# A change to a kernel

A Trainium2 kernel in raw Bass. Each change is traced through the code before it is run; then its result is given, and at the end why.

## The inputs

The reference program's inputs, by name, type and shape:

~~~text
L0_attn_emb: float32 [8, 512, 256]
L0_attn_W1: float32 [256, 256]
L0_attn_W2: float32 [256, 256]
L0_attn_W3: float32 [256, 256]
L0_attn_Wo: float32 [256, 256]
L0_ffn_gate_w: float32 [2, 256]
L0_ffn_w1: float32 [2, 256, 1024]
L0_ffn_b1: float32 [2, 1024]
L0_ffn_w2: float32 [2, 1024, 256]
L0_ffn_b2: float32 [2, 256]
L0_ffn_sw1: float32 [256, 1024]
L0_ffn_sb1: float32 [1024]
L0_ffn_sw2: float32 [1024, 256]
L0_ffn_sb2: float32 [256]
L1_attn_Wq: float32 [256, 1024]
L1_attn_Wk: float32 [256, 256]
L1_attn_Wv: float32 [256, 256]
L1_attn_Wo: float32 [1024, 256]
L1_ffn_w_gate: float32 [704, 256]
L1_ffn_w_up: float32 [704, 256]
L1_ffn_w_down: float32 [256, 704]
~~~

## The kernel

This version passes the check below. Parts that the changes do not touch are left out, as marked.

~~~python
import concourse.bass as bass
from concourse import mybir
from contextlib import ExitStack
F32 = mybir.dt.float32
F32R = mybir.dt.float32r
ALU = mybir.AluOpType
ACT = mybir.ActivationFunctionType
AX = mybir.AxisListType
UPTO = 6
P = 128
NBATCH, SEQ, D = 8, 512, 256
TT = SEQ // P
KD = D // P
HID = 1024
HJ = HID // P
NEXP = 3
STEPS = NEXP * HJ
LAG = 2
NH = LAG + 1
EPS = 1e-5
INTER, BLK = 704, 16
RW = 88
CH = INTER // 2
KI = [(0, 128), (128, 128), (256, 128), (384, 128), (512, 96), (608, 96)]
XB, HB, WB = TT * D // BLK, INTER // BLK, INTER // RW * D // BLK
STEP = 2.0 ** 22
H1, KV1, D1 = 16, 4, 64
QT1 = SEQ // P
S1 = H1 * QT1
TL1 = 9
WQKV = (H1 + 2 * KV1) * D1
FLAT1 = KV1 + H1 // 2
H0, D0 = 8, 32
# ... lines 34 to 40 stand in the diff
        n *= d
    flat = arena[:, start:start + n]
    if len(dims) == 1:
        return flat
    names = "abcd"[:len(dims)]
    return flat.rearrange(f"p ({' '.join(names)}) -> p {' '.join(names)}", **dict(zip(names, dims)))
class Layout:
    def __init__(self, arena, start, end):
        self.arena, self.at, self.end = arena, start, end
    def take(self, *dims):
        n = 1
        for d in dims:
            n *= d
        view = arena_view(self.arena, self.at, *dims)
        self.at += n
        assert self.at <= self.end, (self.at, self.end)
        return view
def macaron(nc, emb, l0, ffn0, l1, ffn1, tables, out):
    with ExitStack() as ctx:
        def sb(name, shape, dt):
            return ctx.enter_context(nc.sbuf_tensor(name, shape, dt))
        x = sb("x", [P, NBATCH * TT, D], F32)
        ident = sb("ident", [P, P], F32)
        half_neg = sb("half_neg", [P, TT], F32)
        ln_stats = sb("ln_stats", [P, TT, 6], F32)
# ... lines 66 to 72 left out
        R_ELEMS, F_ELEMS = 32128, 12416
        rounded = sb("rounded", [P, R_ELEMS], F32R)
        plain = sb("plain", [P, F_ELEMS], F32)
        psum = ctx.enter_context(nc.psum_tensor("psum", [P, 8, 512], F32))
        common = {n: ctx.enter_context(nc.semaphore(n)) for n in ("consts", "x_in", "out")}
        LN_SEMS = "ln_stat ln_mv ln_var ln_rstd xn"
        def ln_moments(dve, S, b):
            for t in range(TT):
                last = nc.vector.bn_stats(ln_stats[:, t, :], x[:, b * TT + t, :])
            last.then_inc(S["ln_stat"], 1)
            dve.wait_ge(S["ln_stat"], b + 1)
            nc.vector.tensor_copy(ln_mean[:, :], ln_stats[:, :, 1])
            for t in range(TT):
                last = nc.vector.bn_aggr(ln_mv[:, t, :], ln_stats[:, t, :])
            last.then_inc(S["ln_mv"], 1)
            dve.wait_ge(S["ln_mv"], b + 1)
            nc.vector.tensor_scalar(ln_var[:, :], ln_mv[:, :, 1], EPS, None, ALU.add).then_inc(S["ln_var"], 1)
        def ln_normalise(dve, S, b, xn, xn_free):
            dve.wait_ge(S["ln_rstd"], b + 1)
            xn_free(dve, b)
            for t in range(TT):
                last = nc.vector.tensor_scalar(xn[:, t, :], x[:, b * TT + t, :], ln_mv[:, t, 0:1],
                                               ln_rstd[:, t:t + 1], ALU.subtract, ALU.mult)
            last.then_inc(S["xn"], 1)
        def ln_vector(dve, S, b, xn, xn_free):
            ln_moments(dve, S, b)
            ln_normalise(dve, S, b, xn, xn_free)
# ... lines 100 to 102 left out
        def matmul3(out_, w_hi, w_lo, v_hi, v_lo, start, stop):
            nc.tensor.matmul(out_, w_hi, v_hi, start=start, stop=False)
            nc.tensor.matmul(out_, w_hi, v_lo, start=False, stop=False)
            return nc.tensor.matmul(out_, w_lo, v_hi, start=False, stop=stop)
        class Routed:
            R = Layout(rounded, 0, R_ELEMS)
            F = Layout(plain, 0, F_ELEMS)
# ... lines 110 to 112 left out
            xT_hi, xT_lo = R.take(KD, SEQ), R.take(KD, SEQ)
            h_hi, h_lo = R.take(NH, SEQ), R.take(NH, SEQ)
            raw = F.take(2, KD * HID)
            rows = F.take(P)
            xn = F.take(TT, D)
# ... lines 118 to 122 left out
            xT_ps = psum[:, 4:6, :]
            yT_ps = psum[:, 6:8, :].rearrange("p a (t d) -> p (a t) d", d=D)
            SEMS = ("rows raw0 raw1 w_hi w_lo cols gate_d gate_hi gate_lo " + LN_SEMS +
                    " xT_ps xT_hi xT_lo gate_ps mask h_ps h_masked h_hi h_lo l2 y_sb yT_ps x_new")
        NW = 2 * NEXP
        def routed_sync(sp, S):
# ... lines 129 to 136 left out
            for c in range(NW):
                e, second = c // 2, c % 2
                w = (w2 if second else w1)[e] if e < 2 else (sw2 if second else sw1)
                dst = Routed.raw[:, c % 2, :].rearrange("p (k n) -> p k n", n=D if second else HID)
# ... lines 141 to 143 left out
        def routed_weight(c):
            e = c // 2
            flat = (lambda v: v.rearrange("p a b -> p (a b)"))
# ... lines 147 to 149 left out
        def routed_scalar(act, S):
            R_ = Routed
            def xT_hi(b):
                act.wait_ge(S["xT_ps"], b + 1)
                act.wait_ge(S["h_ps"], STEPS * b)
                for k in range(KD):
                    nc.scalar.activation(R_.xT_hi[:, k, :], R_.xT_ps[:, k, :], ACT.Copy).then_inc(S["xT_hi"], 1)
# ... lines 157 to 160 left out
            def batch(b, final):
                for s in range(STEPS):
                    if s < 2 * HJ:
                        act.wait_ge(S["h_masked"], 2 * HJ * b + s + 1)
                        src = R_.h_masked[:, s % 2, :]
                    else:
                        act.wait_ge(S["h_ps"], STEPS * b + s + 1)
                        src = R_.h_ps[:, s % 2, :]
                    act.wait_ge(S["h_lo"], STEPS * b + max(s - 1, 0))
                    act.wait_ge(S["l2"], STEPS * b + max(s - NH + 1, 0))
                    nc.scalar.activation(R_.h_full[:, s % 2, :], src, ACT.Relu, bias=bias_t[:, s:s + 1])
                    nc.scalar.activation(R_.h_hi[:, s % NH, :], src, ACT.Relu,
                                         bias=bias_t[:, s:s + 1]).then_inc(S["h_hi"], 1)
                if not final:
                    xT_hi(b + 1)
                act.wait_ge(S["l2"], STEPS * (b + 1))
                act.wait_ge(S["yT_ps"], b)
                for k in range(KD):
                    nc.scalar.activation(R_.y_sb[:, k, :], R_.y_ps[:, k, :], ACT.Identity,
                                         bias=y_bias[:, k:k + 1], scale=0.5).then_inc(S["y_sb"], 1)
# ... lines 181 to 185 left out
            def batch(b):
                ln_gpsimd(pool, S, b)
# ... lines 188 to 190 left out
        def routed_vector(dve, S):
            R_ = Routed
# ... lines 193 to 211 left out
            def xn_free(eng, b):
                eng.wait_ge(S["xT_ps"], b)
            def xT_lo(b):
                for k in range(KD):
                    dve.wait_ge(S["xT_hi"], KD * b + k + 1)
                    nc.vector.tensor_tensor(R_.xT_lo[:, k, :], R_.xT_ps[:, k, :], R_.xT_hi[:, k, :].bitcast(F32),
                                            ALU.subtract).then_inc(S["xT_lo"], 1)
            ln_vector(dve, S, 0, R_.xn, xn_free)
            xT_lo(0)
            def batch(b, final):
# ... lines 222 to 241 left out
                for h in range(2):
                    xs = x[:, bass.ds(b * TT + 2 * h, 2), :]
                    nc.vector.tensor_tensor(xs, xs, R_.yT_ps[:, 2 * h:2 * h + 2, :],
                                            ALU.add).then_inc(S["x_new"], 1)
# ... lines 246 to 249 left out
        def routed_tensor(pe, S):
            R_ = Routed
            pe.wait_ge(S["rows"], 5 * 16)
            nc.tensor.transpose(psum[:, 0, 0:34], R_.rows[0:34, :], ident[0:34, 0:34]).then_inc(S["cols"], 1)
            def transpose_x(b):
                pe.wait_ge(S["xn"], b + 1)
                pe.wait_ge(S["mask"], b)
                for k in range(KD):
                    for t in range(TT):
                        last = nc.tensor.transpose(R_.xT_ps[:, k, t * P:(t + 1) * P],
                                                   R_.xn[:, t, k * P:(k + 1) * P], ident[:, :])
                last.then_inc(S["xT_ps"], 1)
            transpose_x(0)
            pe.wait_ge(S["gate_lo"], 1)
            pe.wait_ge(S["w_lo"], NW)
            def layer1(b, s):
# ... lines 266 to 272 left out
                for k in range(KD):
                    cols = slice(j * P, (j + 1) * P)
# ... lines 275 to 277 left out
            def layer2(b, s):
                e, j = s // HJ, s % HJ
                pe.wait_ge(S["h_lo"], STEPS * b + s + 1)
                for k in range(KD):
                    cols = slice(k * P, (k + 1) * P)
# ... lines 283 to 285 left out
            def batch(b, final):
                pe.wait_ge(S["xT_lo"], KD * (b + 1))
                for k in range(KD):
                    last = matmul3(R_.xT_ps[:, 0, :], R_.gate_hi[:, k, :], R_.gate_lo[:, k, :],
                                   R_.xT_hi[:, k, :], R_.xT_lo[:, k, :], k == 0, k == KD - 1)
                last.then_inc(S["gate_ps"], 1)
                for s in range(STEPS + LAG):
                    if s < STEPS:
                        layer1(b, s)
                    if s >= LAG:
                        layer2(b, s - LAG)
                    if s == 12 and not final:
                        transpose_x(b + 1)
                pe.wait_ge(S["y_sb"], KD * (b + 1))
                pe.wait_ge(S["x_new"], 2 * b)
                for t in range(TT):
                    for k in range(KD):
                        last = nc.tensor.transpose(R_.yT_ps[:, t, k * P:(k + 1) * P],
                                                   R_.y_sb[:, k, t * P:(t + 1) * P], ident[:, :])
                last.then_inc(S["yT_ps"], 1)
            batch(0, False)
            with pe.Fori(1, NBATCH - 1) as b:
                batch(b, False)
            batch(NBATCH - 1, True)
        class Attn0:
            R = Layout(rounded, 0, R_ELEMS)
            F = Layout(plain, 0, F_ELEMS)
            wqk_hi, wqk_lo = R.take(KD, 2 * D), R.take(KD, 2 * D)
            wv_hi, wv_lo = R.take(KD, D), R.take(KD, D)
# ... lines 315 to 320 stand in the diff
            pT_hi, pT_lo = R.take(QT0, SEQ), R.take(QT0, SEQ)
            on_hi, on_lo = R.take(QT0, D), R.take(QT0, D)
# ... lines 323 to 383 stand in the diff
                act.wait_ge(S["w_ps"], i + 1)
                nc.scalar.activation(dst, psum[:, i, :].rearrange("p (k n) -> p k n", k=KD),
                                     ACT.Copy).then_inc(S["w_hi"], 1)
            for j in range(QT0):
# ... lines 388 to 407 stand in the diff
                        h, i = divmod(e, QT0)
                        act.wait_ge(S["neg_max"], S0 * b + e + 1)
                        if i == 0:
                            act.wait_ge(S["pT_ps"], S0 * b + max(e - QT0, 0))
                        nc.scalar.activation(A.prob[:, h % 2, i, :], A.s_ps[:, e % 2, :], ACT.Exp,
                                             bias=A.neg_max[:, e:e + 1],
                                             accum_out=A.row_sum[:, i * H0 + h:i * H0 + h + 1]
                                             ).then_inc(S["prob"], 1)
                    if 0 <= t < S0:
                        act.wait_ge(S["pT_ps"], S0 * b + t + 1)
                        act.wait_ge(S["av"], S0 * b + max(t - QT0 + 1, 0))
                        nc.scalar.activation(A.pT_hi[:, t % QT0, :], A.pT_ps[:, t % 2, :],
                                             ACT.Copy).then_inc(S["pT_hi"], 1)
                    h, i = divmod(t - 2, QT0)
                    if i == QT0 - 1 and h >= 0:
                        act.wait_ge(S["av"], S0 * b + QT0 * (h + 1))
# ... lines 424 to 439 stand in the diff
            dve.wait_ge(S["zero"], 1)
            for e in range(2):
                for j in range(QT0):
                    for half in range(2):
                        for c2 in range(2):
                            src = A.raw[:, 3, e, :].rearrange("p (t c) -> p c t", c=8)[:, 2 * j + c2]
# ... lines 446 to 451 stand in the diff
                dve.wait_ge(S["w_hi"], i + 1)
                nc.vector.tensor_tensor(lo, psum[:, i, :].rearrange("p (k n) -> p k n", k=KD), hi.bitcast(F32),
                                        ALU.subtract).then_inc(S["w_lo"], 1)
            for j in range(QT0):
# ... lines 456 to 492 stand in the diff
                        dve.wait_ge(S["s_ps"], S0 * b + g + 1)
                        nc.vector.tensor_reduce(A.neg_max[:, g:g + 1], A.s_ps[:, g % 2, :], AX.X, ALU.max,
                                                negate=True).then_inc(S["neg_max"], 1)
                    if 0 <= t < S0:
                        dve.wait_ge(S["pT_hi"], S0 * b + t + 1)
# ... lines 498 to 532 stand in the diff
            for i in range(3):
                for k in range(KD):
                    for t in range(2):
                        last = nc.tensor.transpose(psum[:, i, k * D + t * P:k * D + (t + 1) * P],
                                                   A.raw[:, i, t, k * P:(k + 1) * P], ident[:, :])
                last.then_inc(S["w_ps"], 1)
            pe.wait_ge(S["sel"], 1)
            for j in range(QT0):
                for half in range(2):
                    for e in range(2):
                        last = nc.tensor.transpose(psum[:, 3 + j, half * D + e * P:half * D + (e + 1) * P],
# ... lines 544 to 578 stand in the diff
                        h, i = divmod(g, QT0)
                        pe.wait_ge(S["prob"], S0 * b + max(g - 1, 0))
                        nc.tensor.matmul(A.s_ps[:, g % 2, :], A.q[:, h, i * P:(i + 1) * P], A.k[:, h, :],
                                         start=True, stop=True).then_inc(S["s_ps"], 1)
                    if 0 <= t < S0:
                        h, i = divmod(t, QT0)
                        pe.wait_ge(S["prob"], S0 * b + QT0 * (h + 1))
                        pe.wait_ge(S["pT_lo"], S0 * b + max(t - 1, 0))
                        for j in range(QT0):
                            last = nc.tensor.transpose(A.pT_ps[:, t % 2, j * P:(j + 1) * P],
                                                       A.prob[:, h % 2, j, i * P:(i + 1) * P], ident[:, :])
                        last.then_inc(S["pT_ps"], 1)
                    if 0 <= a < S0:
                        h, i = divmod(a, QT0)
                        if i == 0:
                            pe.wait_ge(S["o_sb"], H0 * b + max(h - 1, 0))
                        pe.wait_ge(S["pT_lo"], S0 * b + a + 1)
                        for n, part in enumerate((A.pT_hi, A.pT_lo)):
# ... lines 597 to 622 stand in the diff
            wg_hi, wg_lo = R.take(KD, 2 * INTER), R.take(KD, 2 * INTER)
            wd_hi, wd_lo = R.take(len(KI), D), R.take(len(KI), D)
            xT_hi, xT_lo = R.take(TT, KD, P), R.take(TT, KD, P)
            hT_hi, hT_lo = R.take(2, len(KI) * P), R.take(2, len(KI) * P)
            xn = F.take(TT, D)
            x_abs = F.take(TT, D)
            xv = F.take(2, D)
            silu = F.take(2, INTER)
            h = F.take(2, INTER)
            h_abs = F.take(2, INTER)
            hv = F.take(2, INTER)
            x_amax, x_scale, x_inv = F.take(XB), F.take(XB), F.take(XB)
            x_back = F.take(XB)
            h_amax, h_scale, h_inv = F.take(HB), F.take(HB), F.take(HB)
            h_back = F.take(2, HB)
            W = Layout(plain, 0, F_ELEMS)
            raw_g, raw_u = W.take(INTER // RW, D), W.take(INTER // RW, D)
            raw_d = W.take(2, INTER)
            raw_abs = W.take(INTER // RW * D)
            w_amax, w_scale = W.take(WB), W.take(WB)
            w_inv, w_back = W.take(WB), W.take(WB)
            g_ps = psum[:, 0:4, 0:CH]
            hT_ps = psum[:, 4:6, :].rearrange("p a n -> p (a n)")
            y_ps = psum[:, 6, 0:D]
            xT_ps = psum[:, 7, 0:KD * P]
            SEMS = ("raw wq w_abs wv w_ps w_hi w_lo " + LN_SEMS + " xq x_abs xv xT_ps xT_hi xT_lo g_ps u_ps silu"
# ... lines 649 to 652 left out
        def quantise_scale(dve, sem, n, v, amax, scale, inv, back):
            nc.vector.tensor_reduce(amax, blocks(v), AX.X, ALU.max, apply_absolute_value=True).then_inc(sem, 1)
            dve.wait_ge(sem, n + 1)
            nc.vector.tensor_scalar(scale, amax, 1.0 / 6.0, 1e-12, ALU.mult, ALU.max).then_inc(sem, 1)
            dve.wait_ge(sem, n + 2)
            nc.vector.reciprocal(inv, scale).then_inc(sem, 1)
# ... lines 659 to 661 left out
            nc.vector.scalar_tensor_tensor(blocks(v), blocks(v), (1.0 - 2.0 ** -22) / STEP, wide, ALU.mult,
                                           ALU.mult).then_inc(sem, 1)
        def quantise_round(dve, sem, n, v, size):
            nc.vector.scalar_tensor_tensor(v, size, 1.5, v, ALU.max, ALU.add).then_inc(sem, 1)
            dve.wait_ge(sem, n + 5)
            nc.vector.scalar_tensor_tensor(v, size, 1.5, v, ALU.max, ALU.subtract).then_inc(sem, 1)
# ... lines 668 to 670 left out
        def fp4_weights():
            F_ = Fp4
            flat = (lambda v: v.rearrange("p a b -> p (a b)"))
            return [flat(F_.raw_g)[0:RW], flat(F_.raw_u)[0:RW], F_.raw_d[:, 0, :], F_.raw_d[:, 1, :]]
        def fp4_sync(sp, S):
            F_ = Fp4
            wg, wu, wd = ffn1
            sp.dma_start(F_.raw_g[0:RW], wg.rearrange("(t p) d -> p t d", p=RW)).then_inc(S["raw"], 16)
            sp.dma_start(F_.raw_u[0:RW], wu.rearrange("(t p) d -> p t d", p=RW)).then_inc(S["raw"], 16)
            sp.dma_start(F_.raw_d, wd.rearrange("(t p) n -> p t n", p=P)).then_inc(S["raw"], 16)
        def fp4_scalar(act, S):
            F_ = Fp4
# ... lines 683 to 686 left out
            for n in range(8):
                act.wait_ge(S["w_ps"], n + 1)
                nc.scalar.activation(fp4_wg(F_.wg_hi, n), psum[:, n, 0:CH], ACT.Copy).then_inc(S["w_hi"], 1)
            for n in range(3):
                act.wait_ge(S["w_ps"], 9 + n)
# ... lines 692 to 697 left out
            def xT_hi(g, slot):
                act.wait_ge(S["xT_ps"], g + 1)
                nc.scalar.activation(F_.xT_hi[:, slot], F_.xT_ps.rearrange("p (k n) -> p k n", k=KD),
                                     ACT.Copy).then_inc(S["xT_hi"], 1)
# ... lines 702 to 733 left out
        def fp4_wg(w, n):
            matrix, k, half = n // 4, n // 2 % 2, n % 2
            at = matrix * INTER + half * CH
            return w[:, k, at:at + CH]
        def fp4_gpsimd(pool, S):
            F_ = Fp4
# ... lines 740 to 757 left out
        def fp4_vector(dve, S):
            F_ = Fp4
# ... lines 760 to 781 left out
            def prepare_x(b):
                ln_vector(dve, S, b, F_.xn, lambda eng, b: None)
                dve.wait_ge(S["xn"], b + 1)
                xn = F_.xn.rearrange("p t d -> p (t d)")
# ... lines 786 to 788 left out
            def xT_lo(g, slot):
                dve.wait_ge(S["xT_hi"], g + 1)
                nc.vector.tensor_tensor(F_.xT_lo[:, slot], F_.xT_ps.rearrange("p (k n) -> p k n", k=KD),
                                        F_.xT_hi[:, slot].bitcast(F32), ALU.subtract).then_inc(S["xT_lo"], 1)
# ... lines 793 to 799 left out
            def add_y(g):
                dve.wait_ge(S["y_ps"], g + 1)
                xs = x[:, g, :]
                nc.vector.scalar_tensor_tensor(xs, F_.y_ps, 0.5, xs, ALU.mult, ALU.add).then_inc(S["x_new"], 1)
# ... lines 804 to 843 left out
        def fp4_tensor(pe, S):
            F_ = Fp4
            for n in range(8):
                matrix, k, half = n // 4, n // 2 % 2, n % 2
                pe.wait_ge(S["wv"], matrix + 1)
                raw = (F_.raw_g, F_.raw_u)[matrix]
# ... lines 850 to 854 left out
            for n in range(3):
                pe.wait_ge(S["w_lo"], n + 1)
                for i in range(2):
                    at, k = KI[2 * n + i]
# ... lines 859 to 863 left out
            def transpose_x(g, slot):
                pe.wait_ge(S["xv"], g + 1)
                pe.wait_ge(S["xT_lo"], g)
                for k in range(KD):
                    last = nc.tensor.transpose(F_.xT_ps[:, k * P:(k + 1) * P], F_.xv[:, slot % 2, k * P:(k + 1) * P],
                                               ident[:, :])
                last.then_inc(S["xT_ps"], 1)
            def gate_up(g, slot):
                pe.wait_ge(S["xT_lo"], g + 1)
                for c in range(4):
# ... lines 874 to 877 left out
                    cols = slice(c * CH, (c + 1) * CH)
# ... lines 879 to 890 left out
            def down(g, q):
                pe.wait_ge(S["hT_lo"], g + 1)
                pe.wait_ge(S["x_new"], g)
                for i, (at, k) in enumerate(KI):
                    cols = slice(i * P, (i + 1) * P)
# ... lines 896 to 920 left out
        class Attn1:
            R = Layout(rounded, 0, R_ELEMS)
            F = Layout(plain, 0, F_ELEMS)
            w_hi, w_lo = R.take(KD, WQKV), R.take(KD, WQKV)
            wo_hi, wo_lo = R.take(H1, D), R.take(H1, D)
# ... lines 926 to 930 left out
            pT_hi, pT_lo = pT[:, 0], pT[:, 1]
            xT = pT.rearrange("p a b c -> p (a b c)").rearrange("p (a b c) -> p a b c", a=2, b=KD)
            xT_hi, xT_lo = xT[:, 0], xT[:, 1]
            xn = F.take(TT, D)
            cos = F.take(TT, 2, D1 // 2)
            sin = F.take(TT, 2, D1)
            row_sum, r_sum, neg_max = F.take(3 * QT1), F.take(3 * QT1), F.take(3 * QT1)
            prob_at = F.at
            prob = F.take(3, QT1, SEQ)
            by_cos, by_sin = F.take(D + D1 * H1), F.take(D + D1 * H1)
            y_sb = by_cos[:, 0:KD * SEQ].rearrange("p (k n) -> p k n", k=KD)
            G = Layout(plain, prob_at, F_ELEMS)
            roped = G.take(TT, 2 * D + D1 * H1)
            G = Layout(plain, prob_at, F_ELEMS)
# ... lines 945 to 968 left out
            def batch(b, final):
                for h in range(H1):
                    if h == 2 and not final:
                        ln_gpsimd(pool, S, b + 1)
                    pool.wait_ge(S["r_sum"], H1 * b + h + 1)
                    for j in range(QT1):
                        pr = A.prob[:, h % 3, j, :]
                        at = QT1 * (h % 3) + j
                        nc.gpsimd.tensor_tensor(pr, pr, A.r_sum[:, at:at + 1].to_broadcast([P, SEQ]),
                                                ALU.mult).then_inc(S["norm"], 1)
# ... lines 979 to 1036 left out
            nc.vector.tensor_tensor(A.w_lo, A.raw, A.w_hi.bitcast(F32), ALU.subtract).then_inc(S["w_lo"], 1)
            dve.wait_ge(S["w_hi"], 2)
            nc.vector.tensor_tensor(A.wo_lo, A.raw_o, A.wo_hi.bitcast(F32), ALU.subtract).then_inc(S["w_lo"], 1)
# ... lines 1040 to 1120 left out
                    nc.vector.tensor_tensor(xs, xs, A.yT_ps[:, 2 * h:2 * h + 2, :], ALU.add).then_inc(S["x_new"], 1)
# ... lines 1122 to 1259 left out
    cos = np.repeat(np.cos(angle), 2, axis=-1).reshape(P, D)
    sin = np.stack((-np.sin(angle), np.sin(angle)), axis=-1).reshape(P, D)
    scale = H0 ** -0.5
    inv1 = (1.0 / np.float32(10000.0) ** (np.arange(0, D1, 2, dtype=np.float32) / np.float32(D1))).astype(np.float32)
    tokens = (np.arange(TT)[None, :] * P + np.arange(P)[:, None]).astype(np.float32)
# ... lines 1265 to 1267 left out
    both = (lambda a: np.stack((a * D1 ** -0.5, a), 2).astype(np.float32))
# ... lines 1269 to 1289 left out
~~~

## The check

Each version is built for the chip and then run in the instruction-level simulator with its race detector on. The run must end, and the outputs must be finite and agree with the reference within bounds. A version can fail by a data race, a semaphore race, a deadlock, NaN or inf, wrong values, a read of memory that it has not written, or a refusal by the build. The simulator fills memory that was never written with NaN and refuses most reads of bytes that still belong to an earlier tile. The race detector takes semaphore waits and drains, with what follows from them, as order. Queue order serves between TensorE's matmuls and transposes, except in the row-tile case below; on another engine it does not order a compute instruction's write after an earlier compute instruction's read, whatever the distance. It also counts as data races, when nothing orders them, two engines on one PSUM bank and 32-partition quadrant, reads included; two matmuls from different row tiles of one tiling mode into one bank and quadrant; and two Pool instructions in which different Q7 cores both read or both write the same 16 partitions, the cores being counted from each operand's start partition. A wait on an engine's compute instruction covers its earlier compute instructions. Most reads of SBUF or PSUM bytes last written under another tensor's name are refused, padding included.

## Change 1, to the kernel above

~~~diff
--- before.py
+++ after.py
@@ -34,7 +34,7 @@
 QT0 = SEQ // P
 S0 = H0 * QT0
 TL0 = 5
-STACK0 = 16 * 2 * 4 * 4 * 2
+NSTACK0 = 2 * 8
 def arena_view(arena, start, *dims):
     n = 1
     for d in dims:
@@ -315,6 +315,7 @@
             wo_hi, wo_lo = R.take(QT0, 2, D), R.take(QT0, 2, D)
             xT_hi, xT_lo = R.take(KD, SEQ), R.take(KD, SEQ)
             flat_hi, flat_lo = R.take(4, SEQ), R.take(4, SEQ)
+            pick = R.take(4, 4, P)
             q = R.take(H0, SEQ)
             k = R.take(H0, SEQ)
             v = R.take(H0, QT0, 2 * D0)
@@ -323,61 +324,55 @@
             prob = F.take(2, QT0, SEQ)
             xn = F.take(TT, D)
             roped = F.take(TT, 2 * D)
-            by_cos, by_sin = F.take(2, 2 * D), F.take(2, 2 * D)
+            by_cos, by_sin = F.take(2 * D), F.take(2 * D)
             cos, sin = F.take(2 * D), F.take(2 * D)
             o_sb = F.take(2, SEQ)
             o_all = F.take(QT0, D)
             row_sum, neg_max, r_sum = F.take(QT0 * H0), F.take(QT0 * H0), F.take(QT0 * H0)
             raw = prob[:, 0].rearrange("p a (t d) -> p a t d", d=D)
             wo_sel = prob[:, 1].rearrange("p a (b c) -> p (a b) c", c=P)
-            xT_ps = psum[:, 0:2, :]
-            qk_ps = psum[:, 2:4, :]
-            v_ps = psum[:, 4:8, 0:D]
+            oT_ps = psum[:, 0, 0:QT0 * P].rearrange("p (j n) -> p j n", n=P)
+            early_ps = psum[:, 1, :]
+            mix_ps = psum[:, 0:2, :]
             s_ps = psum[:, 2:4, :]
             pT_ps = psum[:, 4:6, :]
+            v_ps = psum[:, 4:8, 0:D]
             o_ps = psum[0:2 * D0, 6:8, :]
-            oT_ps = psum[:, 0:2, 0:QT0 * P].rearrange("p b (j n) -> p b j n", n=P)
-            mix_ps = psum[:, 0:2, :]
-            SEMS = ("raw tables sel zero w_ps w_hi w_lo " + LN_SEMS + " xT_ps xT_hi xT_lo qk_ps rope_t roped v_ps v_hi"
-                    " v_lo flat_ps flat_hi flat_lo stack s_ps neg_max prob pT_ps pT_hi pT_lo av o_sb oT_ps o_red"
-                    " r_sum on on_hi on_lo mix_ps x_new")
+            flat_ps = (2, 3, 0, 1)
+            stack_ps = (4, 5, 6, 7)
+            SEMS = ("raw tables sel zero w_ps w_hi w_lo pick " + LN_SEMS + " xT_ps xT_hi xT_lo qk_ps qk_sb rope_t roped"
+                    " v_ps v_hi v_lo flat_ps flat_hi flat_lo stack_ps stack_act stack_dve s_ps neg_max prob pT_ps"
+                    " pT_hi pT_lo av o_sb oT_ps o_red r_sum on on_hi on_lo mix_ps x_new")
+            MOMENTS, NORMALISE, X_T, PROJECT = 1, 4, (7, 10), (13, 17, 21, 25)
         def attn0_sync(sp, S):
             A = Attn0
             for i, w in enumerate(l0):
                 sp.dma_start(A.raw[:, i], w.rearrange("(t p) d -> p t d", p=P)).then_inc(S["raw"], 16)
             sp.dma_start(A.cos, tables[0]).then_inc(S["tables"], 16)
             sp.dma_start(A.sin, tables[1]).then_inc(S["tables"], 16)
-            def batch(b):
-                sp.wait_ge(S["s_ps"], S0 * b)
-                for qk, stack, parts in ((0, A.q, (A.flat_hi, A.flat_hi, A.flat_lo, A.flat_lo)),
-                                         (1, A.k, (A.flat_hi, A.flat_lo, A.flat_hi, A.flat_lo))):
-                    sp.wait_ge(S["flat_lo"], 4 * b + 2 * qk + 2)
-                    for quarter, flat in enumerate(parts):
-                        for c in range(4):
-                            dst = stack[32 * quarter:32 * quarter + 32].rearrange(
-                                "p h (a c t) -> p c a h t", a=2, c=4)[:, c]
-                            src = flat[32 * c:32 * c + 32, 2 * qk:2 * qk + 2, :].rearrange(
-                                "p a (h t) -> p a h t", h=H0)
-                            for a in range(2):
-                                sp.dma_start(dst[:, a].bitcast(F32), src[:, a].bitcast(F32)).then_inc(S["stack"], 16)
-            batch(0)
-            with sp.Fori(1, NBATCH) as b:
-                batch(b)
         def attn0_gpsimd(pool, S):
             A = Attn0
             nc.gpsimd.memset(A.wo_sel, 0.0)
             nc.gpsimd.memset(A.o_sb, 0.0).then_inc(S["zero"], 1)
-            def batch(b):
+            pool.wait_ge(S["tables"], 2 * 16)
+            def early(b):
                 ln_gpsimd(pool, S, b)
+                sin = A.sin.rearrange("p (n a) -> p n a", a=2)
+                by_sin = A.by_sin.rearrange("p (n a) -> p n a", a=2)
                 for t in range(TT):
-                    pool.wait_ge(S["rope_t"], 2 * (TT * b + t + 1))
-                    if t == 0:
-                        pool.wait_ge(S["flat_ps"], 4 * b)
-                    nc.gpsimd.tensor_tensor(A.roped[:, t, :], A.by_cos[:, t % 2, :], A.by_sin[:, t % 2, :],
-                                            ALU.add).then_inc(S["roped"], 1)
-            batch(0)
+                    qk = A.roped[:, t, :]
+                    pair = qk.rearrange("p (n a) -> p n a", a=2)
+                    pool.wait_ge(S["qk_sb"], TT * b + t + 1)
+                    pool.wait_ge(S["roped"], TT * b + t)
+                    nc.gpsimd.tensor_tensor(A.by_cos, qk, A.cos, ALU.mult)
+                    nc.gpsimd.tensor_tensor(by_sin[:, :, 0], pair[:, :, 1], sin[:, :, 0], ALU.mult)
+                    nc.gpsimd.tensor_tensor(by_sin[:, :, 1], pair[:, :, 0], sin[:, :, 1],
+                                            ALU.mult).then_inc(S["rope_t"], 1)
+                    pool.wait_ge(S["rope_t"], TT * b + t + 1)
+                    nc.gpsimd.tensor_tensor(qk, A.by_cos, A.by_sin, ALU.add).then_inc(S["roped"], 1)
+            early(0)
             with pool.Fori(1, NBATCH) as b:
-                batch(b)
+                early(b)
         def attn0_scalar(act, S):
             A = Attn0
             for i, dst in enumerate((A.wqk_hi[:, :, 0:D], A.wqk_hi[:, :, D:2 * D], A.wv_hi)):
@@ -388,20 +383,36 @@
                 act.wait_ge(S["w_ps"], 4 + j)
                 nc.scalar.activation(A.wo_hi[:, j], psum[:, 3 + j, :].rearrange("p (a n) -> p a n", a=2),
                                      ACT.Copy).then_inc(S["w_hi"], 1)
-            def batch(b):
-                act.wait_ge(S["xT_ps"], b + 1)
-                for k in range(KD):
-                    nc.scalar.activation(A.xT_hi[:, k, :], A.xT_ps[:, k, :], ACT.Copy).then_inc(S["xT_hi"], 1)
+            def xT_hi(b, k):
+                act.wait_ge(S["xT_ps"], KD * b + k + 1)
+                act.wait_ge(S["v_ps"], TT * b)
+                nc.scalar.activation(A.xT_hi[:, k, :], A.early_ps, ACT.Copy).then_inc(S["xT_hi"], 1)
+            def qk_sb(b, t):
+                act.wait_ge(S["qk_ps"], TT * b + t + 1)
+                act.wait_ge(S["flat_ps"], 4 * b)
+                nc.scalar.activation(A.roped[:, t, :], A.early_ps, ACT.Copy).then_inc(S["qk_sb"], 1)
+            for k in range(KD):
+                xT_hi(0, k)
+            for t in range(TT):
+                qk_sb(0, t)
+            def batch(b, first, final):
                 act.wait_ge(S["av"], S0 * b)
                 for t in range(TT):
                     act.wait_ge(S["v_ps"], TT * b + t + 1)
                     for dst, src in v_moves(A.v, A.v_ps, t):
                         last = nc.scalar.activation(dst[:, :, 0:D0], src, ACT.Copy)
                     last.then_inc(S["v_hi"], 1)
-                act.wait_ge(S["stack"], STACK0 * b)
+                if not first:
+                    act.wait_ge(S["on"], b)
+                    nc.scalar.activation(A.on_hi[:, :, :], A.o_all[:, :, :], ACT.Copy).then_inc(S["on_hi"], 1)
                 for g in range(4):
                     act.wait_ge(S["flat_ps"], 4 * b + g + 1)
-                    nc.scalar.activation(A.flat_hi[:, g, :], psum[:, g, :], ACT.Copy).then_inc(S["flat_hi"], 1)
+                    nc.scalar.activation(A.flat_hi[:, g, :], psum[:, A.flat_ps[g], :],
+                                         ACT.Copy).then_inc(S["flat_hi"], 1)
+                for n in range(0, NSTACK0, 2):
+                    act.wait_ge(S["stack_ps"], NSTACK0 * b + n + 1)
+                    dst, src = stack_move(n)
+                    nc.scalar.activation(dst, src, ACT.Copy).then_inc(S["stack_act"], 1)
                 for g in range(S0 + TL0 + 3):
                     e, t = g - 1, g - TL0 - 1
                     if 0 <= e < S0:
@@ -424,16 +435,26 @@
                         act.wait_ge(S["oT_ps"], H0 * b + max(h - 1, 0))
                         nc.scalar.activation(A.o_sb[0:2 * D0, h % 2, :], A.o_ps[:, h % 2, :],
                                              ACT.Copy).then_inc(S["o_sb"], 1)
-                act.wait_ge(S["on"], b + 1)
-                nc.scalar.activation(A.on_hi[:, :, :], A.o_all[:, :, :], ACT.Copy).then_inc(S["on_hi"], 1)
-            batch(0)
-            with act.Fori(1, NBATCH) as b:
-                batch(b)
+                    if not final:
+                        if g - 1 in A.X_T:
+                            xT_hi(b + 1, A.X_T.index(g - 1))
+                        if g - 1 in A.PROJECT:
+                            qk_sb(b + 1, A.PROJECT.index(g - 1))
+            batch(0, True, False)
+            with act.Fori(1, NBATCH - 1) as b:
+                batch(b, False, False)
+            batch(NBATCH - 1, False, True)
+            act.wait_ge(S["on"], NBATCH)
+            nc.scalar.activation(A.on_hi[:, :, :], A.o_all[:, :, :], ACT.Copy).then_inc(S["on_hi"], 1)
         def v_moves(v, ps, t):
             for hp in range(2):
                 for c2 in range(2):
                     src = ps[64 * hp:64 * hp + 64, t, :].rearrange("p (a c d) -> p c a d", c=2, d=D0)[:, c2]
                     yield v[64 * c2:64 * c2 + 64, 2 * t + hp], src
+        def stack_move(n):
+            to = (Attn0.q, Attn0.k)[n // 8]
+            tokens = slice(n % 8 * (SEQ // 8), (n % 8 + 1) * (SEQ // 8))
+            return to[:, :, tokens], psum[:, Attn0.stack_ps[n % 4], :].rearrange("p (h t) -> p h t", h=H0)
         def attn0_vector(dve, S):
             A = Attn0
             dve.wait_ge(S["raw"], 4 * 16)
@@ -446,6 +467,13 @@
                             at = 64 * c2 + 32 * half
                             last = nc.vector.tensor_copy(A.wo_sel[:, (2 * j + half) * 2 + e, at:at + 32], src)
             last.then_inc(S["sel"], 1)
+            ln_moments(dve, S, 0)
+            for kind, quarters in enumerate(((0, 1), (2, 3), (0, 2), (1, 3))):
+                for at in range(4):
+                    last = nc.vector.tensor_scalar(A.pick[:, kind, :, D0 * at:D0 * (at + 1)],
+                                                   ident[:, :].rearrange("p (c d) -> p c d", d=D0),
+                                                   1.0 if at in quarters else 0.0, None, ALU.mult)
+            last.then_inc(S["pick"], 1)
             for i, (lo, hi) in enumerate(((A.wqk_lo[:, :, 0:D], A.wqk_hi[:, :, 0:D]),
                                           (A.wqk_lo[:, :, D:2 * D], A.wqk_hi[:, :, D:2 * D]),
                                           (A.wv_lo, A.wv_hi))):
@@ -456,37 +484,50 @@
                 dve.wait_ge(S["w_hi"], 4 + j)
                 nc.vector.tensor_tensor(A.wo_lo[:, j], psum[:, 3 + j, :].rearrange("p (a n) -> p a n", a=2),
                                         A.wo_hi[:, j].bitcast(F32), ALU.subtract).then_inc(S["w_lo"], 1)
-            dve.wait_ge(S["tables"], 2 * 16)
             def xn_free(eng, b):
-                eng.wait_ge(S["xT_ps"], b)
-            ln_vector(dve, S, 0, A.xn, xn_free)
-            def batch(b, final):
-                for k in range(KD):
-                    dve.wait_ge(S["xT_hi"], KD * b + k + 1)
-                    nc.vector.tensor_tensor(A.xT_lo[:, k, :], A.xT_ps[:, k, :], A.xT_hi[:, k, :].bitcast(F32),
-                                            ALU.subtract).then_inc(S["xT_lo"], 1)
-                cos, sin = A.cos, A.sin.rearrange("p (n a) -> p n a", a=2)
-                for t in range(TT):
-                    dve.wait_ge(S["qk_ps"], TT * b + t + 1)
-                    if t >= 2:
-                        dve.wait_ge(S["roped"], TT * b + t - 1)
-                    src = A.qk_ps[:, t % 2, :]
-                    pair = src.rearrange("p (n a) -> p n a", a=2)
-                    by_sin = A.by_sin[:, t % 2, :].rearrange("p (n a) -> p n a", a=2)
-                    nc.vector.tensor_tensor(A.by_cos[:, t % 2, :], src, cos, ALU.mult).then_inc(S["rope_t"], 1)
-                    nc.vector.tensor_tensor(by_sin[:, :, 0], pair[:, :, 1], sin[:, :, 0], ALU.mult)
-                    nc.vector.tensor_tensor(by_sin[:, :, 1], pair[:, :, 0], sin[:, :, 1],
-                                            ALU.mult).then_inc(S["rope_t"], 1)
+                eng.wait_ge(S["xT_ps"], KD * b)
+            def xT_lo(b, k):
+                dve.wait_ge(S["xT_hi"], KD * b + k + 1)
+                nc.vector.tensor_tensor(A.xT_lo[:, k, :], A.early_ps, A.xT_hi[:, k, :].bitcast(F32),
+                                        ALU.subtract).then_inc(S["xT_lo"], 1)
+            def normalise(b):
+                dve.wait_ge(S["prob"], S0 * (b + 1))
+                nc.vector.reciprocal(A.r_sum, A.row_sum).then_inc(S["r_sum"], 1)
+                dve.wait_ge(S["r_sum"], b + 1)
+                dve.wait_ge(S["o_red"], H0 * (b + 1))
+                o4 = A.o_all.rearrange("p j (h d) -> p (j h) d", h=H0)
+                nc.vector.tensor_tensor(o4, o4, A.r_sum.unsqueeze(2).to_broadcast([P, QT0 * H0, D0]),
+                                        ALU.mult).then_inc(S["on"], 1)
+            def on_lo(b):
+                dve.wait_ge(S["on_hi"], b + 1)
+                nc.vector.tensor_tensor(A.on_lo, A.o_all, A.on_hi.bitcast(F32), ALU.subtract).then_inc(S["on_lo"], 1)
+            def add_mix(b):
+                for e in range(2):
+                    dve.wait_ge(S["mix_ps"], 2 * b + e + 1)
+                    xs = x[:, bass.ds(b * TT + e, 2, 2), :]
+                    nc.vector.tensor_tensor(xs, xs, A.mix_ps[:, e, :].rearrange("p (a d) -> p a d", a=2),
+                                            ALU.add).then_inc(S["x_new"], 1)
+            ln_normalise(dve, S, 0, A.xn, xn_free)
+            for k in range(KD):
+                xT_lo(0, k)
+            def batch(b, first, final):
                 for t in range(TT):
                     dve.wait_ge(S["v_hi"], TT * b + t + 1)
                     for dst, src in v_moves(A.v, A.v_ps, t):
                         last = nc.vector.tensor_tensor(dst[:, :, D0:2 * D0], src, dst[:, :, 0:D0].bitcast(F32),
                                                        ALU.subtract)
                     last.then_inc(S["v_lo"], 1)
+                if not first:
+                    on_lo(b - 1)
                 for g in range(4):
                     dve.wait_ge(S["flat_hi"], 4 * b + g + 1)
-                    nc.vector.tensor_tensor(A.flat_lo[:, g, :], psum[:, g, :], A.flat_hi[:, g, :].bitcast(F32),
-                                            ALU.subtract).then_inc(S["flat_lo"], 1)
+                    nc.vector.tensor_tensor(A.flat_lo[:, g, :], psum[:, A.flat_ps[g], :],
+                                            A.flat_hi[:, g, :].bitcast(F32), ALU.subtract).then_inc(S["flat_lo"], 1)
+                for n in range(1, NSTACK0, 2):
+                    dve.wait_ge(S["stack_ps"], NSTACK0 * b + n + 1)
+                    nc.vector.tensor_copy(*stack_move(n)).then_inc(S["stack_dve"], 1)
+                if not first:
+                    add_mix(b - 1)
                 for g in range(S0 + TL0 + 6):
                     t = g - TL0 - 1
                     if g < S0:
@@ -498,35 +539,27 @@
                         nc.vector.tensor_tensor(A.pT_lo[:, t % QT0, :], A.pT_ps[:, t % 2, :],
                                                 A.pT_hi[:, t % QT0, :].bitcast(F32),
                                                 ALU.subtract).then_inc(S["pT_lo"], 1)
-                    if g == 10 and not final:
-                        ln_moments(dve, S, b + 1)
-                    if g == 13 and not final:
-                        ln_normalise(dve, S, b + 1, A.xn, xn_free)
+                    if not final:
+                        if g == A.MOMENTS:
+                            ln_moments(dve, S, b + 1)
+                        if g == A.NORMALISE:
+                            ln_normalise(dve, S, b + 1, A.xn, xn_free)
+                        if g - 1 in A.X_T:
+                            xT_lo(b + 1, A.X_T.index(g - 1))
                     h, i = divmod(t - 4, QT0)
                     if i == QT0 - 1 and h >= 0:
                         dve.wait_ge(S["oT_ps"], H0 * b + h + 1)
                         nc.vector.tensor_reduce(
                             A.o_all[:, :, h * D0:(h + 1) * D0],
-                            A.oT_ps[:, h % 2, :, 0:2 * D0].rearrange("p j (a d) -> p j d a", a=2),
+                            A.oT_ps[:, :, 0:2 * D0].rearrange("p j (a d) -> p j d a", a=2),
                             AX.X, ALU.add).then_inc(S["o_red"], 1)
-                dve.wait_ge(S["prob"], S0 * (b + 1))
-                nc.vector.reciprocal(A.r_sum, A.row_sum).then_inc(S["r_sum"], 1)
-                dve.wait_ge(S["r_sum"], b + 1)
-                dve.wait_ge(S["o_red"], H0 * (b + 1))
-                o4 = A.o_all.rearrange("p j (h d) -> p (j h) d", h=H0)
-                nc.vector.tensor_tensor(o4, o4, A.r_sum.unsqueeze(2).to_broadcast([P, QT0 * H0, D0]),
-                                        ALU.mult).then_inc(S["on"], 1)
-                dve.wait_ge(S["on_hi"], b + 1)
-                nc.vector.tensor_tensor(A.on_lo, A.o_all, A.on_hi.bitcast(F32), ALU.subtract).then_inc(S["on_lo"], 1)
-                for e in range(2):
-                    dve.wait_ge(S["mix_ps"], 2 * b + e + 1)
-                    xs = x[:, bass.ds(b * TT + e, 2, 2), :]
-                    nc.vector.tensor_tensor(xs, xs, A.mix_ps[:, e, :].rearrange("p (a d) -> p a d", a=2),
-                                            ALU.add).then_inc(S["x_new"], 1)
-            batch(0, False)
+                normalise(b)
+            batch(0, True, False)
             with dve.Fori(1, NBATCH - 1) as b:
-                batch(b, False)
-            batch(NBATCH - 1, True)
+                batch(b, False, False)
+            batch(NBATCH - 1, False, True)
+            on_lo(NBATCH - 1)
+            add_mix(NBATCH - 1)
         def attn0_tensor(pe, S):
             A = Attn0
             pe.wait_ge(S["raw"], 4 * 16)
@@ -544,35 +577,64 @@
                                                    A.wo_sel[:, (2 * j + half) * 2 + e, :], ident[:, :])
                 last.then_inc(S["w_ps"], 1)
             pe.wait_ge(S["w_lo"], 3 + QT0)
-            def batch(b):
-                pe.wait_ge(S["xn"], b + 1)
-                pe.wait_ge(S["x_new"], 2 * b)
+            def transpose_x(b, k):
+                if k == 0:
+                    pe.wait_ge(S["xn"], b + 1)
+                pe.wait_ge(S["xT_lo"], KD * b + k)
+                for t in range(TT):
+                    last = nc.tensor.transpose(A.early_ps[:, t * P:(t + 1) * P], A.xn[:, t, k * P:(k + 1) * P],
+                                               ident[:, :])
+                last.then_inc(S["xT_ps"], 1)
+            def project(ps, w_hi, w_lo, t):
+                cols = slice(t * P, (t + 1) * P)
                 for k in range(KD):
+                    last = matmul3(ps, A.xT_hi[:, k, cols], A.xT_lo[:, k, cols], w_hi[:, k, :], w_lo[:, k, :],
+                                   k == 0, k == KD - 1)
+                return last
+            def project_qk(b, t):
+                pe.wait_ge(S["xT_lo"], KD * (b + 1))
+                pe.wait_ge(S["qk_sb"], TT * b + t)
+                project(A.early_ps, A.wqk_hi, A.wqk_lo, t).then_inc(S["qk_ps"], 1)
+            def mix(b):
+                pe.wait_ge(S["on_lo"], b + 1)
+                for e in range(2):
+                    for half in range(2):
+                        for j in range(QT0):
+                            cols = slice(e * P, (e + 1) * P)
+                            last = matmul3(A.mix_ps[:, e, half * D:(half + 1) * D],
+                                           A.wo_hi[:, j, half, cols], A.wo_lo[:, j, half, cols],
+                                           A.on_hi[:, j, :], A.on_lo[:, j, :], j == 0, j == QT0 - 1)
+                    last.then_inc(S["mix_ps"], 1)
+            for k in range(KD):
+                transpose_x(0, k)
+            for t in range(TT):
+                project_qk(0, t)
+            pe.wait_ge(S["pick"], 1)
+            def batch(b, first, final):
+                for t in range(TT):
+                    project(A.v_ps[:, t, :], A.wv_hi, A.wv_lo, t).then_inc(S["v_ps"], 1)
+                for g in range(4):
+                    if g == 0:
+                        pe.wait_ge(S["roped"], TT * (b + 1))
                     for t in range(TT):
-                        last = nc.tensor.transpose(A.xT_ps[:, k, t * P:(t + 1) * P],
-                                                   A.xn[:, t, k * P:(k + 1) * P], ident[:, :])
-                last.then_inc(S["xT_ps"], 1)
-                pe.wait_ge(S["xT_lo"], KD * (b + 1))
-                def project(ps, w_hi, w_lo, t):
-                    cols = slice(t * P, (t + 1) * P)
-                    for k in range(KD):
-                        last = matmul3(ps, A.xT_hi[:, k, cols], A.xT_lo[:, k, cols], w_hi[:, k, :], w_lo[:, k, :],
-                                       k == 0, k == KD - 1)
-                    return last
-                for t in range(TT):
-                    if t >= 2:
-                        pe.wait_ge(S["rope_t"], 2 * (TT * b + t - 1))
-                    project(A.qk_ps[:, t % 2, :], A.wqk_hi, A.wqk_lo, t).then_inc(S["qk_ps"], 1)
-                    project(A.v_ps[:, t, :], A.wv_hi, A.wv_lo, t).then_inc(S["v_ps"], 1)
-                pe.wait_ge(S["roped"], TT * (b + 1))
-                for g in range(4):
-                    for t in range(TT):
-                        last = nc.tensor.transpose(psum[:, g, t * P:(t + 1) * P],
+                        last = nc.tensor.transpose(psum[:, A.flat_ps[g], t * P:(t + 1) * P],
                                                    A.roped[:, t, g * P:(g + 1) * P], ident[:, :])
                     last.then_inc(S["flat_ps"], 1)
-                pe.wait_ge(S["flat_lo"], 4 * (b + 1))
                 pe.wait_ge(S["v_lo"], TT * (b + 1))
-                pe.wait_ge(S["stack"], STACK0 * (b + 1))
+                for n in range(NSTACK0):
+                    g, c = n // 4, n % 4
+                    if c == 0:
+                        pe.wait_ge(S["flat_lo"], 4 * b + g + 1)
+                    if n >= 4:
+                        pe.wait_ge(S["stack_dve" if n % 2 else "stack_act"], NSTACK0 // 2 * b + n // 2 - 1)
+                    for part, flat in enumerate((A.flat_hi, A.flat_lo)):
+                        last = nc.tensor.matmul(psum[:, A.stack_ps[n % 4], :], A.pick[:, g // 2 * 2 + part, c, :],
+                                                flat[:, g, :], start=part == 0, stop=part == 1)
+                    last.then_inc(S["stack_ps"], 1)
+                    if n == 13 and not first:
+                        mix(b - 1)
+                pe.wait_ge(S["stack_act"], NSTACK0 // 2 * (b + 1))
+                pe.wait_ge(S["stack_dve"], NSTACK0 // 2 * (b + 1))
                 for g in range(S0 + TL0 + 5):
                     t, a = g - TL0, g - TL0 - 2
                     if g < S0:
@@ -597,26 +659,30 @@
                             last = nc.tensor.matmul(A.o_ps[:, h % 2, :], A.v[:, h, i, :], part[:, a % QT0, :],
                                                     start=i == 0 and n == 0, stop=i == QT0 - 1 and n == 1)
                         last.then_inc(S["av"], 1)
+                    if not final:
+                        if g in A.X_T:
+                            pe.wait_ge(S["x_new"], 2 * b)
+                            transpose_x(b + 1, A.X_T.index(g))
+                        if g in A.PROJECT:
+                            project_qk(b + 1, A.PROJECT.index(g))
                     h, i = divmod(a - 2, QT0)
                     if i == QT0 - 1 and h >= 0:
+                        if h == 0:
+                            pe.wait_ge(S["x_new"], 2 * b)
+                        pe.wait_ge(S["o_red"], H0 * b + h)
                         pe.wait_ge(S["o_sb"], H0 * b + h + 1)
-                        pe.wait_ge(S["o_red"], H0 * b + max(h - 1, 0))
                         for j in range(QT0):
-                            last = nc.tensor.transpose(A.oT_ps[:, h % 2, j, :], A.o_sb[:, h % 2, j * P:(j + 1) * P],
+                            last = nc.tensor.transpose(A.oT_ps[:, j, :], A.o_sb[:, h % 2, j * P:(j + 1) * P],
                                                        ident[:, :])
                         last.then_inc(S["oT_ps"], 1)
-                pe.wait_ge(S["on_lo"], b + 1)
-                for e in range(2):
-                    for half in range(2):
-                        for j in range(QT0):
-                            cols = slice(e * P, (e + 1) * P)
-                            last = matmul3(A.mix_ps[:, e, half * D:(half + 1) * D],
-                                           A.wo_hi[:, j, half, cols], A.wo_lo[:, j, half, cols],
-                                           A.on_hi[:, j, :], A.on_lo[:, j, :], j == 0, j == QT0 - 1)
-                    last.then_inc(S["mix_ps"], 1)
-            batch(0)
-            with pe.Fori(1, NBATCH) as b:
-                batch(b)
+                if not final:
+                    pe.wait_ge(S["qk_sb"], TT * (b + 2))
+                pe.wait_ge(S["o_red"], H0 * (b + 1))
+            batch(0, True, False)
+            with pe.Fori(1, NBATCH - 1) as b:
+                batch(b, False, False)
+            batch(NBATCH - 1, False, True)
+            mix(NBATCH - 1)
         class Fp4:
             R = Layout(rounded, 0, R_ELEMS)
             F = Layout(plain, 0, F_ELEMS)
~~~

### Trace

1. Hunks in order.
 - `STACK0` becomes `NSTACK0 = 16`.
 - Attn0 gains `pick` (R, 4·4·128 = 2048 elements). `by_cos`/`by_sin` are halved in F. `early_ps` is bank 1, `oT_ps` bank 0, `flat_ps` banks 2, 3, 0, 1, `stack_ps` banks 4 to 7.
 - sync: the stacking DMAs are removed.
 - gpsimd: rope is now done in place on `roped`.
 - scalar: `xT_hi`, `qk_sb` and `stack_move` are new, and `on_hi` moves to the next batch.
 - vector: `pick` is built; `normalise`, `on_lo` and `add_mix` are split out.
 - tensor: the next batch's transposes and projections go into the g loop; stacking is by matmul; `mix` is delayed.

2. Space. R before `pick`: wqk 2·1024, wv 2·512, wo 2·(4·2·256 = 2048), xT 2·1024, flat 2·2048, q 4096, k 4096, v 8·4·64 = 2048, pT 2·2048, on 2·1024. Sums: 2048+1024+4096+2048+4096 = 13312; with q, k, v 23552; pT 4096 gives 27648; on 2048 gives 29696. With `pick` it is 31744, under 32128. F shrinks. It fits.

3. Stacking algebra. `pick[:, kind, c, 32·at+d]` is ident[p, 32c+d] when `at` is in quarters. With `pick` stationary, output row 32·at+d equals flat[32c+d]. Old q parts were hi, hi, lo, lo; kinds 0 (hi: 0,1) and 1 (lo: 2,3) agree. Old k was hi, lo, hi, lo; kinds 2 (0,2) and 3 (1,3) agree. `g//2*2+part` gives 0/1 for g=0,1 and 2/3 for g=2,3. The output column is (h t) of group 2qk+a. Old dst: `"p h (a c t) -> p c a h t"`, token = a·256 + c·64 + t. New: n%8 = 4a+c, tokens 64·(4a+c). They agree. The source free layout (h t) has t = 64, and `psum[...].rearrange("p (h t)", h=8)` matches. The `pick` tile is F32R and DVE writes it; 0 and 1 are exact. Input `ident` as [P,4,32] and output `pick[:, kind, :, 32at:...]` as [P,4,32] match in shape.

4. Setup order. Can `ln_moments(0)` or `pick` race? `ident` is waited for outside the printed lines. `pick` increments once after 16 ops, and the Vector queue's completion wait covers earlier ones; PE waits `pick` ≥ 1. Setup PSUM uses banks 0 to 6; PE waits `w_lo` ≥ 7 before `early_ps`, which closes reuse of those banks, `w_hi` being implied through DVE. `prob` overlays `raw` and `wo_sel`; all PE reads of those precede `w_ps`, and DVE `sel` reads precede too. `row_sum` and `roped` are separate.

5. Prologue. `transpose_x(0,0)` waits xn ≥ 1, xT_lo ≥ 0, writes bank 1. ACT `xT_hi(0,0)` waits xT_ps ≥ 1, then DVE `xT_lo` waits xT_hi ≥ 1. PE k=1 waits xT_lo ≥ 1. `project_qk(0,0)` waits xT_lo ≥ 2, qk_sb ≥ 0; t=1 waits qk_sb ≥ 1. Bank 1 has one user at a time. DVE issues `xT_lo(0,*)` after `ln_normalise`; ACT issues `ln_rstd` somewhere unseen (gpsimd's `ln_gpsimd` supplies it). Pool's early(0) calls `ln_gpsimd` first: no cycle.

6. Pool rope. `qk_sb` ≥ t+1, `roped` ≥ t guards the reuse of `by_cos` against the prior add's read. Three multiplies, inc `rope_t`, wait, then add into `qk`. Is the add's write over `roped` ordered after the reads by the three? The wait covers them. All on the same partitions, but are two Pool instructions "different cores" sharing partitions? Each operand starts at partition 0, so core k takes the same 16. Two SBUF inputs in quadrant 0 each. Closed. For PE, t=0..3 `roped` waits TT(b+1).

7. roped rewritten by ACT `qk_sb(b+1,t)`: waits flat_ps ≥ 4(b+1), since flat_ps ≥ 4·b' with b' = b+1. PE's transposes of batch b read `roped` before. The Pool's adds of batch b precede them. Closed.

8. Batch head. PE `v_ps` writes banks 4 to 7. Batch b ≥ 1: the last users are pT (4, 5) and, on partitions 0 to 63, o_ps (6, 7); above those in 6 and 7 it is the stacking of b-1, closed by PE's waits on `stack_act` and `stack_dve`. `pT_ps` last read by DVE pT_lo: PE waited pT_lo ≥ S0·b+a+1 up to 32 for the last av. `o_ps` last read by ACT o_sb: PE waited o_sb ≥ 8 before the last oT. Closed. `xT_hi/lo` for b written earlier and waited in project_qk. `xT_hi(b+1,k)` waits v_ps ≥ TT(b+1) by formula `TT*b` with b+1, so the v projections have read xT; qk projections of batch b come earlier on PE. DVE xT_lo follows xT_hi. Closed.

9. flat transposes: banks 2, 3 then 0, 1. Bank 2, 3 last held s_ps, read by DVE neg_max and ACT prob. PE waited prob ≥ S0·b+32 for the last h. Prob waits neg_max. Bank 0: `oT_ps`, PE waits o_red ≥ 8(b+1). Bank 1: PE waits qk_sb ≥ TT(b+2) at the batch end, count for b+1 complete. Prologue batch 0: bank 1 needs qk_sb ≥ 4; PE waits roped ≥ 4, and Pool waited qk_sb ≥ 4. Closed.
   In the final batch nothing follows except `mix`, which needs banks 0, 1 free: o_red closes bank 0; bank 1 was read by flat_lo, waited on through g=3.

10. flat_hi writes at batch b: readers were stacking matmuls b-1; ACT waited `flat_ps` of b, which PE issues after those matmuls, and a PE completion covers earlier ones. flat_lo: DVE waits flat_hi. Closed.
   Stacking: bank 4+n%4. n=0..3 over v_ps need v_hi and v_lo: PE waits v_lo ≥ TT(b+1). n=4 reuses bank 4 from n=0 (ACT): wait stack_act ≥ 8b+1; n=5 stack_dve ≥ 8b+1; n=6 act ≥ 8b+2, for n=2's second. Right. n=15 dve ≥ 8b+6, n=11 being the sixth odd. Right.
   q/k writes by ACT and DVE versus PE's s reads of b-1: both wait stack_ps of b, after those reads. q and k tokens are disjoint between even and odd n.

11. Mix at n=13. It writes banks 0, 1 for batch b-1. Banks 0, 1 hold flat g=2, 3 of batch b; n=12 waits flat_lo ≥ 4b+4, so both are read. It waits on_lo ≥ b. ACT does `on_hi` after v_hi before flat_hi, waiting `on` ≥ b; DVE `on_lo(b-1)` after v_lo. `on_hi` write versus mix(b-2) reads: ACT waits `on` ≥ b, DVE normalise(b-1) came after add_mix(b-2), which waited mix_ps. Closed. on_lo in DVE order the same.
   Is DVE stuck? DVE takes odd n to 15 before add_mix(b-1); PE issues n=14, 15 after mix with waits stack_act ≥ 8b+6, dve ≥ 8b+6. No need of add_mix. ACT likewise.

12. Bank 0, 1 after mix: DVE reads in add_mix(b-1). Next writers: transpose_x(b+1,0) at g=7 waits x_new ≥ 2b, which equals two per add for batches 0..b-1. oT h=0 waits x_new ≥ 2b. Closed. A question: does g=7 come before bank 0's first use? a-2 = g-9, i=3 at g=12. Bank 0 and 1 are separate.

13. Main loop early work. DVE moments at g=1, normalise at g=4; xn_free waits xT_ps ≥ KD(b+1) — earlier transposes of `xn` done. `ln_moments` for b+1 overwrites ln_mv, whose readers finished earlier on DVE; is a same-engine order a race? Its previous reader `ln_normalise(b)` signalled `xn`, PE consumed it, and `xT_lo(b,*)` on DVE waited on the result. Closed.
   ACT and DVE serve k=0 at g=8 and k=1 at g=11; PE k=1 at g=10 waits xT_lo ≥ 2(b+1)+1, given at DVE g=8, whose needs are s_ps from PE g=8 and pT_hi t=2. PE g=13 needs DVE g=11. Projects at 13, 17, 21, 25 are drained by ACT at 14, 18, 22, 26. No cycle.

14. oT is single-buffered. PE writes h at g=12+4h with o_red ≥ 8b+h; DVE reduces at g=13+4h. For h=1, PE g=16 needs DVE g=13, which needs oT_ps from PE g=12. Last: PE g=40 of 42, DVE g=41 of 43. Reached.

15. Moved tail buffers. `row_sum` rewrite by ACT in batch b+1 follows `on` ≥ b+1, after the reciprocal. `o_all` rewrite by o_red in b+1 follows oT_ps, after PE's mix, which waited on_lo and hence on_hi. Final tail: ACT `on_hi`, DVE `on_lo`, PE `mix`, DVE `add_mix`, in a chain without a cycle.

16. No fault was found. The riskiest access is `mix(b-1)` overwriting banks 0 and 1 amid stacking, closed by `flat_lo` ≥ 4b+4 at n=12 and afterwards by `x_new` ≥ 2b. Phase boundaries and `ln_gpsimd` are left out. The forecast is a pass.

Verdict before the run: it passes the check (chance of passing: 84 in 100).

### Result

The version passed the check.

## Why change 1 passed

A near version failed with a data race:

~~~text
PsumBankConflict: PSUM bank conflict (core 0): Activation READ(psum) and the earlier PE WRITE(psum) both use PSUM bank 4, partitions 0-31, and nothing orders them: the earlier instruction is PE instruction #2553 and engine Activation is only synchronized with PE instructions through #2547.
Prior Instruction I-4313 :  PE Matmult out=[dt.float32@psum_set+2304:[[4096, 128], [1, 256]]] in=[dt.float32r@rounded_set+2304:[[32128, 128], [1, 256]], dt.float32r@rounded_set+8832:[[32128, 128], [1, 128]]] start_tensor_calc=False stop_tensor_calc=True tile_size=(128, 128) tile_position=(0, 0)  update:S[attn_b_v_ps]++1
[cut]
~~~

From that version to this one:

~~~diff
--- before.py
+++ after.py
@@ -337,8 +337,8 @@
             s_ps = psum[:, 2:4, :]
             pT_ps = psum[:, 4:6, :]
-            v_ps = psum[:, 4:6, :].rearrange("p a (b d) -> p (a b) d", d=D)
+            v_ps = psum[:, 4:8, 0:D]
             o_ps = psum[0:2 * D0, 6:8, :]
-            flat_ps = (2, 3, 6, 7)
-            stack_ps = (4, 5, 2, 3)
+            flat_ps = (2, 3, 0, 1)
+            stack_ps = (4, 5, 6, 7)
             SEMS = ("raw tables sel zero w_ps w_hi w_lo pick " + LN_SEMS + " xT_ps xT_hi xT_lo qk_ps qk_sb rope_t roped"
                     " v_ps v_hi v_lo flat_ps flat_hi flat_lo stack_ps stack_act stack_dve s_ps neg_max prob pT_ps"
@@ -621,11 +621,9 @@
                                                    A.roped[:, t, g * P:(g + 1) * P], ident[:, :])
                     last.then_inc(S["flat_ps"], 1)
-                if not first:
-                    mix(b - 1)
                 pe.wait_ge(S["v_lo"], TT * (b + 1))
                 for n in range(NSTACK0):
                     g, c = n // 4, n % 4
                     if c == 0:
-                        pe.wait_ge(S["flat_lo"], 4 * b + max(g, 1) + 1)
+                        pe.wait_ge(S["flat_lo"], 4 * b + g + 1)
                     if n >= 4:
                         pe.wait_ge(S["stack_dve" if n % 2 else "stack_act"], NSTACK0 // 2 * b + n // 2 - 1)
@@ -634,4 +632,6 @@
                                                 flat[:, g, :], start=part == 0, stop=part == 1)
                     last.then_inc(S["stack_ps"], 1)
+                    if n == 13 and not first:
+                        mix(b - 1)
                 pe.wait_ge(S["stack_act"], NSTACK0 // 2 * (b + 1))
                 pe.wait_ge(S["stack_dve"], NSTACK0 // 2 * (b + 1))
~~~

The closest break is `v_ps`. PE issues four `project(A.v_ps[:, t, :], ...)` groups without a wait between them, while ACT starts on tile t as soon as `act.wait_ge(S["v_ps"], TT * b + t + 1)` passes. `v_ps = psum[:, 4:8, 0:D]` gives each t its own bank, so reading bank 4 for t=0 meets no write for t=1, which goes to bank 5.

The near version packed two tiles into a bank: `psum[:, 4:6, :]` split into 256-column halves puts t=0 and t=1 in bank 4. The message names a PE write at `psum_set+2304`. 2304 = 4·512 + 256, the second half of bank 4, which is t=1. ACT was synchronized through #2547, and the write is #2553. The gap of six is one `project` (KD=2 times three matmuls), so ACT had waited for t=0 only.

The columns are disjoint, but the check counts two engines on one bank and 32-partition quadrant. The Trainium skill's PSUM page says the same of the chip, disjoint columns included.

Four v banks occupy 6 and 7, so `flat_ps` takes 0 and 1 for g=2, 3. Mixing at n=13, after `flat_lo` ≥ 4b+4, keeps those reads ahead of `mix_ps`.

The trace in hindsight. Two steps are wrong in part. Step 5 says that ACT issues `ln_rstd`, but `attn0_scalar`, printed in full, increments no such semaphore; its parenthesis, which names `ln_gpsimd` on the Pool side, is the reading that fits the code. Step 9 frees bank 1 for the final `mix` by `flat_lo`, but in the last batch `mix(b - 1)` writes that bank after those reads; its reader is `add_mix(b - 1)`, and PE's wait `x_new` ≥ 2b before oT h=0 is what closes it. Step 10's stacking counts, step 12's `x_new` waits and step 14's loop ends all recount correctly. The trace still closed less than it should: step 8 checked `v_ps` in banks 4 to 7 only against the earlier `pT_ps`, `o_ps` and stacking users, and never asked whether ACT or DVE reads tile t while PE writes tile t+1. That is the near version's fault, and one bank per t is what closes it. Step 16 ranked `mix(b-1)` as riskiest instead; its waits do close that. Step 4 took `ident`'s wait from left-out lines; the pass bears that out for this check.

To carry over. When a change re-lays PSUM buffers whose tiles are produced and evacuated one at a time, check that the tile being read and the next one being written lie in different banks or quadrants, or that waits order the two, because disjoint columns of one bank and quadrant still conflict when nothing orders them.
